# A change to a kernel

A Trainium2 kernel in Tile for eight cores. Each change is traced through the code before it is run; then its result is given, and at the end why.

## The inputs

From the reference program:

~~~python
kernel_name = 'mk_adj_preln_d1_adj_128_044989'
_drawn_inputs = setup_float32
def setup_float32(seed: int = 0):
    np.random.seed(seed)
    _w = jnp.asarray
    def _rec_inputs():
        import jax
        import jax.numpy as jnp
        _gk = jax.random.key(0)
        x = -0.003407 + 1.001 * jax.random.normal(jax.random.fold_in(_gk, 1), (3327, 128), jnp.float32)
        _a = jax.random.bernoulli(jax.random.fold_in(_gk, 2), 0.00240457, (3327, 3327))
        _a = jnp.logical_or(_a, jnp.swapaxes(_a, -1, -2))
        _a = jnp.logical_or(_a, jnp.eye(3327, dtype=bool))
        _af = _a.astype(jnp.float32)
        _af = _af * jax.random.uniform(jax.random.fold_in(_gk, 3), (3327, 3327), jnp.float32, 0.05, 5.06092)
        adj = _af
        return x, adj
    x, adj = _rec_inputs()
    def _L0_gnn_setup():
        import jax, jax.numpy as jnp
        import numpy as np
        N = 1024
        D = 128
        H = 8
        key = jax.random.key(0)
        ks = jax.random.split(key, 7)
        s = (D * H) ** (-0.5)
        return {'x': jax.random.normal(ks[0], (N, D), dtype=jnp.float32), 'spatial_encoding': jax.random.normal(ks[1], (N, N), dtype=jnp.float32), 'edge_encoding': jax.random.normal(ks[2], (N, N), dtype=jnp.float32), 'Wq': jax.random.normal(ks[3], (D * H, D), dtype=jnp.float32) * s, 'Wk': jax.random.normal(ks[4], (D * H, D), dtype=jnp.float32) * s, 'Wv': jax.random.normal(ks[5], (D * H, D), dtype=jnp.float32) * s, 'Wo': jax.random.normal(ks[6], (D, D * H), dtype=jnp.float32) * s}
    _L0_gnn_all = _L0_gnn_setup()
    _L0_gnn_in = {k: v for k, v in _L0_gnn_all.items() if k in ('Wq', 'Wk', 'Wv', 'Wo', )}
    del _L0_gnn_all
    return {
        "x": x,
        "adj": adj,
        "L0_gnn_Wq": _L0_gnn_in["Wq"],
        "L0_gnn_Wk": _L0_gnn_in["Wk"],
        "L0_gnn_Wv": _L0_gnn_in["Wv"],
        "L0_gnn_Wo": _L0_gnn_in["Wo"],
    }
def setup_float32(seed=0):
    import zlib
    import numpy as np
    out = dict(_drawn_inputs(seed))
    spreads = {}
    factors = {'L0_gnn_Wq': 8.0, 'L0_gnn_Wk': 8.0}
    for name, (base, spread) in spreads.items():
        noise = np.random.default_rng([zlib.crc32(name.encode()), seed]).standard_normal(out[name].shape)
        drawn = base * np.exp(spread * noise) if base else spread * noise
        out[name] = jnp.asarray(drawn.astype(out[name].dtype))
    for name, factor in factors.items():
        out[name] = (out[name] * factor).astype(out[name].dtype)
    return out
def setup_inputs():
    return {k: jnp.asarray(v).astype(jnp.bfloat16) for k, v in setup_float32(0).items()}
~~~

## The kernel

This version passes the check below.

~~~python
import concourse.bass as bass
import concourse.tile as tile
from concourse import mybir
BF = mybir.dt.bfloat16
F32 = mybir.dt.float32
ACTF = mybir.ActivationFunctionType
ALU = mybir.AluOpType
AX = mybir.AxisListType
N = 3327
NP = 3328
D = 128
NB = 26
GN = 4
NQ = NP // GN
J = NQ // 104
CH = 416
NCH = NQ // CH
HL = 64
NQUAD = HL // 4
RT = 13
EB = 11
LIMIT = 60.0
HS = N * 8
TILE = 131072
SEGS = [(4 * q * HS // TILE, min(RT, (4 * (q + 1) * HS + 519) // TILE + 1)) for q in range(NQUAD)]
SCALE = 128.0 ** -0.5
def input_shard_spec():
    return {}
def kernel(tc, ins, outs):
    nc = tc.nc
    x, adj = ins["x"], ins["adj"]
    Wq, Wk, Wv, Wo = (ins["L0_gnn_W" + c] for c in "qkvo")
    out = outs[0]
    def geo(eng):
        pid = eng.partition_id()
        return pid // 4, pid % 4
    hg_s, ng_s = geo(nc.sync)
    hg_g, ng_g = geo(nc.gpsimd)
    from contextlib import ExitStack
    PE, ACT, DVE = mybir.EngineType.PE, mybir.EngineType.Activation, mybir.EngineType.DVE
    with ExitStack() as st0:
        cp = st0.enter_context(tc.sbuf_pool(name="const", bufs=1))
        dp = st0.enter_context(tc.tile_pool(name="dram", bufs=1, space=bass.MemoryType.DRAM))
        st = st0.enter_context(ExitStack())
        ps = st.enter_context(tc.psum_pool(name="ps", bufs=1))
        wp = st.enter_context(tc.sbuf_pool(name="work", bufs=2))
        ap_ = st.enter_context(tc.sbuf_pool(name="apool", bufs=3))
        st_adj = ExitStack()
        adjp = st_adj.enter_context(tc.sbuf_pool(name="adjp", bufs=5))
        ms = st0.enter_context(ExitStack())
        ms.enter_context(tc.manual_schedule(
            engines={PE, ACT, DVE, mybir.EngineType.Pool, mybir.EngineType.SP}))
        def sc_tile(shape, dt):
            return ps.tile(shape, dt, tag="sc", bufs=2, name="sc")
        def misc_tile(shape, dt):
            return ps.tile(shape, dt, tag="misc", bufs=1, name="misc")
        def a_tile():
            return ap_.tile([128, 12, CH], BF, tag="A", name="A")
        seg = [{c: dp.tile([(t1 - t0) * TILE + 40960], BF, name="seg%d%s" % (i, c)) for c in "qkv"}
               for i, (t0, t1) in enumerate(SEGS)]
        full = {c: dp.tile([RT * TILE + 40960], BF, name="full" + c) for c in "qkv"}
        oflat = dp.tile([(RT + 1) * TILE], BF, name="oflat")
        mtab = dp.tile([4], F32, name="mtab")
        xs = cp.tile([128, RT, D], BF, name="xs")
        xsrc = x[bass.ds(hg_s * 1663, RT * 128), :].rearrange("(t p) d -> p t d", p=128)
        wts = {}
        def load_w(c, w):
            wn = wp.tile([128, 8, D], BF, name="wn", bufs=4)
            nc.sync.dma_start(wn[:], w[:, :].rearrange("(p t) d -> p t d", p=128))
            wts[c] = wn
        def load_adj(j, an, pad=-30000.0, fill=False, eng=nc.gpsimd):
            r0 = ng_s * NQ + j
            eng.memset(an[0:104, N:NP], pad)
            if j < J - 1:
                nc.sync.dma_start(an[0:104, 0:N], adj[bass.ds(r0, 104, 8), :])
            else:
                nc.sync.dma_start(an[0:96, 0:N], adj[bass.ds(r0, 96, 8), :])
                nc.sync.dma_start(an[96:103, 0:N], adj[bass.ds(r0 + 96 * 8, 7, 8), :])
                nc.sync.dma_start(an[103:104, 0:N], adj[bass.ds((ng_s * 3327 + 2) // 4 + 831, 1), :])
            if fill:
                nc.sync.dma_start(an[104:112, 0:N], adj[0:8, :])
                nc.sync.dma_start(an[104:112, N:NP], adj[0:8, 0:1])
            return an
        def ad_tile(shape):
            return adjp.tile(shape, BF, tag="ad", name="ad")
        nc.sync.dma_start(xs[:, 0:2, :], xsrc[:, 0:2, :])
        load_w("k", Wk)
        load_w("q", Wq)
        identb = cp.tile([128, 128], BF, name="identb")
        identf = cp.tile([128, 128], F32, name="identf")
        nc.gpsimd.memset(identf[:], 0.0)
        nc.gpsimd.affine_select(out=identf[:], in_=identf[:], compare_op=ALU.not_equal, fill=1.0,
                                base=0, pattern=[[-1, 128]], channel_multiplier=1)
        eps = cp.tile([128, 1], F32, name="eps")
        nc.vector.memset(eps[:], 1e-5)
        nc.vector.tensor_copy(identb[:], identf[:])
        an_pro = [a_tile()[:].rearrange("p a b -> p (a b)") for j in range(3)]
        an_pro.append(wp.tile([128, NB, 128], BF, name="KT")[:].rearrange("p a b -> p (a b)"))
        load_adj(0, an_pro[0])
        load_w("v", Wv)
        load_adj(1, an_pro[1])
        load_adj(2, an_pro[2], fill=True)
        Kp = cp.tile([128, NB, 4, 32], BF, name="Kp")
        Qp = cp.tile([112, J, 4, 32], BF, name="Qp")
        Vp = [cp.tile([128, NB, 4, 32], BF, name="Vp%d" % i) for i in range(2)]
        nc.gpsimd.memset(Kp[:], 0.0)
        nc.gpsimd.memset(Qp[:], 0.0)
        nc.gpsimd.memset(Vp[0][:], 0.0)
        nc.gpsimd.memset(Vp[0][:, :, :, 8:9], 1.0)
        mv = cp.tile([128, RT, 2], F32, name="mv")
        rstd = cp.tile([128, RT, 1], F32, name="rstd")
        hT = cp.tile([128, RT * 128], BF, name="hT")
        def ln_stat(t):
            s6 = wp.tile([128, 6], F32, name="s6")
            nc.vector.bn_stats(s6[:], xs[:, t, :])
            nc.vector.bn_aggr(mv[:, t, :], s6[:])
        def ln_rstd(t0, t1):
            sd = wp.tile([128, RT, 1], F32, name="sd")
            nc.scalar.activation(sd[:, t0:t1, :], mv[:, t0:t1, 1:2], ACTF.Sqrt, bias=eps[:])
            nc.vector.reciprocal(rstd[:, t0:t1, :], sd[:, t0:t1, :])
        def ln_apply(t, h):
            nc.vector.tensor_scalar(h, xs[:, t, :], mv[:, t, 0:1], rstd[:, t, :], ALU.subtract, ALU.mult)
        WT = {}
        side = [0]
        def side_tile(shape, dt):
            side[0] += 1
            return misc_tile(shape, dt) if side[0] % 2 else ps.tile(shape, dt, tag="av", bufs=1, name="avp")
        def prep_w(c):
            pt = side_tile([128, 1024], BF)
            for t in range(8):
                nc.tensor.transpose(pt[:, t * 128:(t + 1) * 128], wts[c][:, t, :], identb[:])
            wt = cp.tile([128, 8, 128], BF, name="WT" + c)
            nc.vector.tensor_copy(wt[:], pt[:].rearrange("d (t p) -> d t p", t=8))
            WT[c] = wt[:].rearrange("d t p -> d p t")
        def store_rows(t, c, sb, which):
            for i, (t0, t1) in enumerate(SEGS):
                if t0 <= t < t1 and i in which:
                    nc.sync.dma_start(seg[i][c][(t - t0) * TILE:(t - t0 + 1) * TILE]
                                      .rearrange("(p f) -> p f", p=128), sb[:])
        def store_full(t, c, sb):
            nc.sync.dma_start(full[c][t * TILE:(t + 1) * TILE].rearrange("(p f) -> p f", p=128), sb[:])
        qk2 = {c: cp.tile([128, 128, 1], F32, name="max2" + c) for c in "qk"}
        for c in "qk":
            nc.gpsimd.memset(qk2[c][:], 0.0)
        def norms(c, sb):
            n2 = wp.tile([128, 128, 1], F32, name="n2", bufs=4)
            for u in range(2):
                sq = wp.tile([128, 64, 8], F32, name="sq", bufs=1)
                v = sb[:, u * 512:(u + 1) * 512].rearrange("p (n c) -> p n c", c=8)
                nc.gpsimd.tensor_tensor(sq[:], v, v, ALU.mult)
                for w in (4, 2):
                    nc.gpsimd.tensor_tensor(sq[:, :, 0:w], sq[:, :, 0:w], sq[:, :, w:2 * w], ALU.add)
                nc.gpsimd.tensor_tensor(n2[:, u * 64:(u + 1) * 64, :], sq[:, :, 0:1], sq[:, :, 1:2], ALU.add)
            return lambda: nc.vector.tensor_tensor(qk2[c][:], qk2[c][:], n2[:], ALU.max)
        def flush_upds():
            for upd in upds:
                upd()
            upds.clear()
            yield "free"
        def project(t, c):
            sb = wp.tile([128, 1024], BF, name="pj", bufs=3)
            for u in range(2):
                pp = misc_tile([128, 512], F32)
                nc.tensor.matmul(pp[:], hT[:, t * 128:(t + 1) * 128], WT[c][:, u * 64:(u + 1) * 64, :],
                                 start=True, stop=True)
                yield "dve"
                nc.vector.tensor_copy(sb[:, u * 512:(u + 1) * 512], pp[:])
                if u == 0:
                    yield "pe"
            store_rows(t, c, sb, range(NQUAD))
            store_full(t, c, sb)
            proj_done.add((t, c))
            if c in "qk":
                upds.append(norms(c, sb))
        proj_done = set((0, c) for c in "kqv")
        def project0(c):
            sb = wp.tile([128, 8, D], BF, name="wn", bufs=4)[:].rearrange("p t d -> p (t d)")
            for u in range(2):
                pp = side_tile([128, 512], F32)
                nc.tensor.matmul(pp[:], hT[:, 0:128], WT[c][:, u * 64:(u + 1) * 64, :], start=True, stop=True)
                (nc.vector.tensor_copy if u == 0 else nc.scalar.copy)(sb[:, u * 512:(u + 1) * 512], pp[:])
            store_rows(0, c, sb, [0])
            return sb
        def store0_rest(c):
            store_rows(0, c, sb0[c], range(1, NQUAD))
            store_full(0, c, sb0[c])
        def heads_view(t, base, rows, parts):
            return (t[bass.ds(base, 4 * HS)].rearrange("(a r) -> a r", a=4)[:, 0:rows * 8]
                    .rearrange("a (p f) -> p a f", p=parts))
        class Prep:
            def __init__(self, q):
                self.q = q
                self.base = hg_s * 512 + (4 * q * HS - SEGS[q][0] * TILE)
                self.KT = wp.tile([128, NB, 128], BF, name="KT")
                self.QT = wp.tile([128, J, 112], BF, name="QT")
                self.kn = wp.tile([128, 4, 208], BF, name="kn")
                self.vn = wp.tile([128, 4, 208], BF, name="vn")
                self.qn = wp.tile([104, 4, J * 8], BF, name="qn")
                self.vp = Vp[q % 2]
            def load_kv(self, c, dst):
                for a in range(4):
                    nc.sync.dma_start(dst[:, a, :], seg[self.q][c][bass.ds(self.base + a * HS, NP * 8)]
                                      .rearrange("(p f) -> p f", p=128))
            def load_k(self):
                self.load_kv("k", self.kn)
            def load_q(self):
                nc.sync.dma_start(self.qn[:], heads_view(seg[self.q]["q"], self.base + ng_s * (NQ * 8), NQ, 104))
            def load_v(self):
                self.load_kv("v", self.vn)
            def pads(self):
                nc.gpsimd.tensor_copy(Kp[:, :, :, 0:8], self.kn[:].rearrange("p a (b c) -> p b a c", c=8))
                nc.gpsimd.tensor_copy(Qp[0:104, :, :, 0:8], self.qn[:].rearrange("p a (b c) -> p b a c", c=8))
            def transposes(self):
                nc.sync.dma_start_transpose(self.KT[:], Kp[:].rearrange("p b a c -> p (b a c)"))
                nc.sync.dma_start_transpose(self.QT[:], Qp[:].rearrange("p b a c -> p (b a c)"))
            def transposes_pe(self):
                pt = sc_tile([128, 3, 1024], BF)
                for b in range(24):
                    nc.tensor.transpose(pt[:, b // 8, (b % 8) * 128:(b % 8 + 1) * 128],
                                        Kp[:, b].rearrange("p a c -> p (a c)"), identb[:])
                for g in range(3):
                    nc.vector.tensor_copy(self.KT[:, 8 * g:8 * g + 8, :],
                                          pt[:, g, :].rearrange("p (b k) -> p b k", k=128))
                pt = sc_tile([128, 2, 1024], BF)
                for b in range(24, NB):
                    nc.tensor.transpose(pt[:, 0, (b - 24) * 128:(b - 23) * 128],
                                        Kp[:, b].rearrange("p a c -> p (a c)"), identb[:])
                for j in range(J):
                    nc.tensor.transpose(pt[:, 1, j * 112:(j + 1) * 112],
                                        Qp[:, j].rearrange("p a c -> p (a c)"), identb[0:112, 0:112])
                nc.vector.tensor_copy(self.QT[:], pt[:, 1, 0:J * 112].rearrange("p (j q) -> p j q", q=112))
                nc.vector.tensor_copy(self.KT[:, 24:NB, :], pt[:, 0, 0:256].rearrange("p (b k) -> p b k", k=128))
            def pad_v(self):
                nc.gpsimd.tensor_copy(self.vp[:, :, :, 0:8], self.vn[:].rearrange("p a (b c) -> p b a c", c=8))
        def quad_prep(q):
            p = Prep(q)
            p.load_k()
            p.load_q()
            p.load_v()
            p.pads()
            p.transposes()
            p.pad_v()
            return p.KT, p.QT, p.vp
        E = cp.tile([128, NB, NQ], BF, name="E")
        def early_perm(j):
            anp = ad_tile([112, NB, 128])
            r = 104 if j < 2 else 112
            nc.vector.tensor_copy(anp[0:r], an_pro[j][0:r, 0:NP].rearrange("p (m b) -> p b m", b=NB))
            return anp
        def early_E(j, anp):
            pt = sc_tile([128, 3, 1024], BF)
            for b in range(NB):
                nc.tensor.transpose(pt[:, b // 9, (b % 9) * 104:(b % 9 + 1) * 104], anp[0:104, b, :],
                                    identb[0:104, 0:104])
            for g in range(3):
                nb = min(9, NB - 9 * g)
                nc.scalar.activation(E[:, 9 * g:9 * g + nb, j * 104:(j + 1) * 104],
                                     pt[:, g, 0:nb * 104].rearrange("p (b q) -> p b q", b=nb),
                                     ACTF.Exp, scale=2.0)
        def late_load(j):
            an = load_adj(j, ad_tile([112, NP]), fill=True, eng=nc.vector)
            yield
            anp = ad_tile([112, NB, 128])
            nc.vector.tensor_copy(anp[:], an[:].rearrange("p (m b) -> p b m", b=NB))
            et_load(j, anp)
        def et_load(j, anp):
            ets[j] = ad_tile([128, NB, 112])
            nc.sync.dma_start_transpose(ets[j][:], anp[:].rearrange("p b m -> p (b m)"))
        def late_exp(j, g):
            nb = min(9, NB - g)
            nc.scalar.activation(E[:, g:g + nb, j * 104:(j + 1) * 104], ets[j][:, g:g + nb, 0:104],
                                 ACTF.Exp, scale=2.0)
        late = {2: [lambda: next(lgen[4], 0)], 6: [lambda: next(lgen[5], 0)], 7: [lambda: next(lgen[6])],
                13: [lambda: next(lgen[6], 0), lambda: next(lgen[7])], 20: [lambda: next(lgen[7], 0)]}
        for j, i0 in ((4, 10), (5, 14), (6, 20), (7, 29)):
            for n in range(3):
                late.setdefault(i0 + n, []).append(lambda j=j, n=n: late_exp(j, 9 * n))
        h01 = wp.tile([128, 2, D], BF, name="h01", bufs=1)
        ln_stat(0)
        ln_stat(1)
        ln_rstd(0, 2)
        for t in range(2):
            ln_apply(t, h01[:, t, :])
        pt0 = sc_tile([128, 256], BF)
        for t in range(2):
            nc.tensor.transpose(pt0[:, t * 128:(t + 1) * 128], h01[:, t, :], identb[:])
        nc.vector.tensor_scalar_max(hT[:, 0:256], pt0[:], 0.0)
        prep_w("k")
        prep_w("q")
        sb0 = {"k": project0("k")}
        sb0["q"] = project0("q")
        load_adj(3, an_pro[3], fill=True)
        anp0 = early_perm(0)
        p0 = Prep(0)
        p0.load_k()
        p0.load_q()
        early_E(0, anp0)
        anp1 = early_perm(1)
        anp2 = early_perm(2)
        prep_w("v")
        early_E(1, anp1)
        ets = {}
        et_load(2, anp2)
        anp3 = early_perm(3)
        sb0["v"] = project0("v")
        p0.pads()
        et_load(3, anp3)
        p0.load_v()
        p0.transposes_pe()
        upds = [norms(c, sb0[c]) for c in "qk"]
        for j in (2, 3):
            for g in range(0, NB, 9):
                late_exp(j, g)
        p0.pad_v()
        prepped = p0.KT, p0.QT, p0.vp
        lgen = {j: late_load(j) for j in range(4, J)}
        next(lgen[4])
        next(lgen[5])
        zt = cp.tile([128, 128], BF, name="zt")
        nc.vector.memset(zt[:], 0.0)
        for c in "kqv":
            store0_rest(c)
        for c in "qkv":
            n = (SEGS[-1][1] - SEGS[-1][0]) * TILE
            nc.sync.dma_start(seg[-1][c][n:n + 1024].rearrange("(p f) -> p f", p=8), zt[0:8, :])
            nc.sync.dma_start(full[c][RT * TILE:RT * TILE + 1024].rearrange("(p f) -> p f", p=8), zt[0:8, :])
        nc.gpsimd.memset(Vp[1][:], 0.0)
        nc.gpsimd.memset(Vp[1][:, :, :, 8:9], 1.0)
        nc.sync.dma_start(xs[:, 2:, :], xsrc[:, 2:, :])
        wo_n = wp.tile([128, 8, 128], BF, name="wn", bufs=4)
        nc.sync.dma_start(wo_n[:], Wo[:, :].rearrange("p (t k) -> p t k", t=8))
        m4 = cp.tile([1, 4], F32, name="m4")
        nc.gpsimd.memset(m4[:], 1.0)
        nc.gpsimd.memset(m4[:, 3:4], 0.0)
        qmask = cp.tile([104, J], F32, name="qmask")
        nc.gpsimd.memset(qmask[:], 1.0)
        def setup_rest():
            nc.gpsimd.dma_start(mtab[:].rearrange("(o f) -> o f", o=1), m4[:])
            nc.gpsimd.dma_start(qmask[103:104, J - 1:J], mtab[bass.ds(ng_g, 1)].rearrange("(o f) -> o f", o=1))
            yield
            for t in range(RT + 1):
                nc.gpsimd.dma_start(oflat[t * TILE:(t + 1) * TILE].rearrange("(p r f) -> p r f", p=128, f=128),
                                    zt[:].unsqueeze(1).broadcast_to([128, 8, 128]))
                if t % 4 == 3:
                    yield
        def prep_wo():
            pt = misc_tile([128, 1024], BF)
            for t in range(8):
                nc.tensor.transpose(pt[:, t * 128:(t + 1) * 128], wo_n[:, t, :], identb[:])
                if t % 4 == 3:
                    yield "pe" if t == 3 else "dve"
            nc.vector.tensor_copy(WTo[:], pt[:].rearrange("p (t d) -> p t d", t=8))
        WTo = cp.tile([128, 8, 128], BF, name="WTo")
        ysend = cp.tile([128, EB * 128 + 8], BF, name="ysend")
        ylast = cp.tile([128, RT - EB, 128], BF, name="ylast")
        groups = []
        for q in range(NQUAD):
            for c in range(NCH):
                for m0 in range(0, NB, 3):
                    nm = min(3, NB - m0)
                    for g0 in range(0, 4 * nm, 3):
                        groups.append((q, c, m0, nm, g0, min(3, 4 * nm - g0)))
        osbs = {}
        stored = set()
        ydone = set()
        tail = None
        def finish_unit(q, c, avp):
            avs = wp.tile([128, CH], F32, name="avs")
            nc.vector.tensor_copy(avs[:], avp[:])
            yield "pe"
            pt = misc_tile([104, 4, 128], F32)
            for s in range(2):
                nc.tensor.transpose(pt[:, s, :], avs[:, s * 104:(s + 1) * 104], identf[:])
            yield "pe"
            for s in range(2, 4):
                nc.tensor.transpose(pt[:, s, :], avs[:, s * 104:(s + 1) * 104], identf[:])
            yield "dve"
            osb = osbs[q]
            pv = pt[:].rearrange("p s (a c) -> p s a c", a=4)
            rec = wp.tile([104, 4, 4, 1], F32, name="rec")
            nc.vector.reciprocal(rec[:], pv[:, :, :, 8:9])
            nc.vector.tensor_tensor(rec[:], rec[:],
                                    qmask[:, 4 * c:4 * c + 4].unsqueeze(2).unsqueeze(3).broadcast_to([104, 4, 4, 1]),
                                    ALU.mult)
            nc.vector.tensor_tensor(osb[:, :, 4 * c:4 * c + 4, :].rearrange("p a j c -> p j a c"),
                                    pv[:, :, :, 0:8], rec[:].broadcast_to([104, 4, 4, 8]), ALU.mult)
            if c == NCH - 1:
                eng, hg, ng = (nc.sync, hg_s, ng_s) if q >= NQUAD - 2 else (nc.gpsimd, hg_g, ng_g)
                eng.dma_start(heads_view(oflat, hg * 512 + 4 * q * HS + ng * (NQ * 8), NQ, 104),
                              osb[:].rearrange("p a j c -> p a (j c)"))
                stored.add(q)
        def proj_out(k, last=False):
            OT = wp.tile([128, 8, 128], BF, name="OT")
            src = oflat[k * TILE:(k + 1) * TILE].rearrange("(p f) -> p f", p=128)
            if last:
                O = wp.tile([128, 1024], BF, name="O", bufs=1)
                nc.sync.dma_start(O[:], src)
                yield "wait"
                yield "pe"
                pt = misc_tile([128, 1024], BF)
                for t in range(8):
                    nc.tensor.transpose(pt[:, t * 128:(t + 1) * 128], O[:, t * 128:(t + 1) * 128], identb[:])
                    if t == 3:
                        yield "pe"
                yield "dve"
                nc.vector.tensor_copy(OT[:], pt[:].rearrange("p (t r) -> p t r", t=8))
            else:
                nc.sync.dma_start_transpose(OT[:], src)
                yield "wait"
            yield "pe"
            py = misc_tile([128, 128], F32)
            for t in range(8):
                nc.tensor.matmul(py[:], OT[:, t, :], WTo[:, t, :], start=(t == 0), stop=(t == 7))
                if t == 3:
                    yield "pe"
            yield "dve"
            nc.vector.tensor_copy(ysend[:, k * 128:(k + 1) * 128] if k < EB else ylast[:, k - EB, :], py[:])
            ydone.add(k)
        def hT_rest():
            for t in range(2, RT):
                ln_stat(t)
                if t % 2:
                    yield "free"
            ln_rstd(2, RT)
            yield "hold"
            hall = wp.tile([128, RT - 2, D], BF, name="hall", bufs=1)
            for t in range(2, RT):
                ln_apply(t, hall[:, t - 2, :])
                if t % 3 == 0:
                    yield "free"
            nc.vector.tensor_scalar_max(hall[:], hall[:], 0.0)
            nc.sync.dma_start_transpose(hT[:, 256:].rearrange("d (t r) -> d t r", r=128),
                                        hall[:].rearrange("p t d -> p (t d)"))
            yield "hold"
        amax = cp.tile([128, 4 * J], F32, name="amax")
        nc.gpsimd.memset(amax[:], 0.0)
        ftab = dp.tile([384], F32, name="ftab")
        nc.gpsimd.memset(ysend[:, EB * 128:], 0.0)
        def adj_stat(j):
            an = load_adj(j, ad_tile([112, NP]), pad=0.0)
            yield "wait"
            for n in range(4):
                yield "slow"
                nc.vector.tensor_reduce(amax[0:104, 4 * j + n:4 * j + n + 1], an[0:104, 832 * n:832 * (n + 1)],
                                        AX.X, ALU.max, apply_absolute_value=True)
        def make_flag():
            st3 = cp.tile([128, 3], F32, name="st3")
            for n, c in enumerate("qk"):
                nc.vector.tensor_reduce(st3[:, n:n + 1], qk2[c][:, :, 0], AX.X, ALU.max)
            nc.vector.tensor_reduce(st3[:, 2:3], amax[:], AX.X, ALU.max)
            yield "free"
            nc.gpsimd.dma_start(ftab[:].rearrange("(p f) -> p f", f=3), st3[:])
            row = wp.tile([128, 64, 8], F32, name="sq", bufs=1)[0:1].rearrange("o a b -> o (a b)")[:, 0:384]
            nc.gpsimd.dma_start(row, ftab[:].rearrange("(o f) -> o f", o=1))
            yield "wait"
            m3 = cp.tile([1, 3, 1], F32, name="m3")
            nc.vector.tensor_reduce(m3[:, :, 0], row.rearrange("o (p f) -> o f p", f=3), AX.X, ALU.max)
            lim = cp.tile([1, 1], F32, name="lim")
            nc.vector.tensor_scalar(lim[:], m3[:, 2, :], -2.0, LIMIT, ALU.mult, ALU.add)
            nc.vector.tensor_scalar_max(lim[:], lim[:], 0.0)
            yield "free"
            nc.vector.tensor_tensor(lim[:], lim[:], lim[:], ALU.mult)
            qk = cp.tile([1, 1], F32, name="qk")
            nc.vector.tensor_scalar(qk[:], m3[:, 0, :], SCALE, None, ALU.mult)
            nc.vector.tensor_scalar(m3[:, 1, :], m3[:, 1, :], SCALE, None, ALU.mult)
            yield "free"
            nc.vector.tensor_tensor(qk[:], qk[:], m3[:, 1, :], ALU.mult)
            nc.vector.tensor_tensor(ysend[0:1, EB * 128:EB * 128 + 1], qk[:], lim[:], ALU.is_ge)
        def early_exchange():
            st_adj.close()
            fp = st.enter_context(tc.sbuf_pool(name="fin", bufs=1))
            every = fp.tile([128, 8, EB * 128 + 8], BF, name="every")
            with tc.collective(replica_groups=[list(range(8))], shared_outs=[every[:]], sems=1) as cc:
                (recv,) = cc.sems
                cc.remote_dma_broadcast_einops(every[:], ysend[:], remote_sem=recv, repeat="R p f -> S p R f")
                cc.wait_inc(recv, 16, acquire=[every[:]])
            ev = every[:, :, 0:EB * 128].rearrange("p r (k d) -> p r k d", d=128)
            xr = fp.tile([128, 2, EB, 128], BF, name="xr")
            xb = fp.tile([128, 2, 2, 128], BF, name="xb")
            for hg in range(2):
                r0 = 1663 * hg
                nc.sync.dma_start(xr[:, hg], x[r0:r0 + EB * 128, :].rearrange("(t p) d -> p t d", p=128))
                nc.sync.dma_start(xb[:, hg], x[r0 + EB * 128:r0 + RT * 128, :].rearrange("(t p) d -> p t d", p=128))
            e0 = fp.tile([1, 128], F32, name="e0")
            nc.gpsimd.tensor_tensor(e0[:], ev[0:1, 4, 0, :], ev[0:1, 5, 0, :], ALU.add)
            nc.gpsimd.tensor_tensor(e0[:], e0[:], ev[0:1, 6, 0, :], ALU.add)
            nc.gpsimd.tensor_tensor(e0[:], e0[:], ev[0:1, 7, 0, :], ALU.add)
            e127 = fp.tile([128, 128], F32, name="e127")
            nc.gpsimd.memset(e127[:], 0.0)
            nc.gpsimd.dma_start(e127[127:128, :], e0[:])
            for hg in range(2):
                for k0 in range(0, EB, 4):
                    kn_ = min(4, EB - k0)
                    acc = fp.tile([128, 4, 128], F32, name="acc", bufs=1)[:, 0:kn_, :]
                    xk = xr[:, hg, k0:k0 + kn_, :]
                    nc.gpsimd.tensor_tensor(acc, xk, ev[:, 4 * hg, k0:k0 + kn_, :], ALU.add)
                    for r in range(1, 4):
                        nc.gpsimd.tensor_tensor(xk if r == 3 else acc, acc, ev[:, 4 * hg + r, k0:k0 + kn_, :], ALU.add)
            x12 = fp.tile([128, 2, 2, 128], F32, name="x12")
            nc.gpsimd.tensor_copy(x12[:], xb[:])
            nc.gpsimd.tensor_tensor(x12[:, 0, 1, :], x12[:, 0, 1, :], e127[:], ALU.add)
            return fp, xr, x12, every
        def early_out(xr):
            nc.sync.dma_start(out[0:EB * 128, :].rearrange("(t p) d -> p t d", p=128), xr[:, 0])
            nc.sync.dma_start(out[1664:1791, :], xr[1:128, 1, 0, :])
            nc.sync.dma_start(out[1791:1663 + EB * 128, :].rearrange("(t p) d -> p t d", p=128), xr[:, 1, 1:])
        from collections import deque
        lane = deque()
        lane2 = deque()
        state = {"cur": None, "gap": 0, "cur2": None, "ready2": 0}
        waiting = deque()
        fin = deque()
        class Task:
            def __init__(self, gen, ready=0):
                self.gen, self.need, self.ready = gen, "pe", ready
        def run_one(i, pe_ok, force=False):
            cur = state["cur"]
            if fin and (cur is None or cur.need in ("wait", "free", "slow", "hold")):
                if cur is not None:
                    (waiting if cur.need == "wait" else lane).appendleft(cur)
                cur = state["cur"] = fin.popleft()
            if cur is not None and cur.need == "wait" and cur.ready > i and not force:
                waiting.append(cur)
                cur = state["cur"] = None
            if cur is None:
                if waiting and (waiting[0].ready <= i or force or not lane):
                    cur = waiting.popleft()
                elif lane:
                    cur = lane.popleft()
                else:
                    return
                if not isinstance(cur, Task):
                    cur = Task(cur)
                state["cur"] = cur
            if not force and (i < max(cur.ready, state["gap"]) or (cur.need in ("pe", "slow") and not pe_ok)):
                return
            try:
                prev = cur.need
                cur.need = next(cur.gen)
                if prev == "pe" and cur.need == "dve":
                    cur.need = next(cur.gen)
                    prev = "dve"
                cur.ready = i + (8 if cur.need in ("wait", "hold") else 3 if cur.need == "slow" else 1)
            except StopIteration:
                state["cur"] = None
                prev = "dve"
            if prev == "dve":
                state["gap"] = i + 3
        def run_two(i):
            if state["cur2"] is None:
                if not lane2:
                    return
                state["cur2"] = lane2.popleft()
            if i < state["ready2"]:
                return
            try:
                next(state["cur2"])
                state["ready2"] = i + 3
            except StopIteration:
                state["cur2"] = None
        def drain_lane(i, upto=None):
            while (state["cur"] is not None or lane or fin or waiting) and (upto is None or not upto <= proj_done):
                run_one(i, True, True)
        pend_mul, pend_av = deque(), deque()
        done_k = 0
        A = avp = None
        ops = {0: prepped}
        LAG = 3
        def emit_av(q, c, m, Atile, ml, av_t):
            vp = ops[q][2]
            for a in range(4):
                nc.tensor.matmul(av_t[32 * a:32 * a + 32, :], vp[:, m, a, :], Atile[:, 4 * ml + a, :],
                                 start=(m == 0), stop=(m == NB - 1), tile_position=(0, 32 * a))
        def emit_mul(i, args):
            q, c, m, Atile, ml, _ = args
            Am = Atile[:, 4 * ml:4 * ml + 4, :]
            nc.vector.tensor_tensor(Am, Am, E[:, m:m + 1, c * CH:c * CH + CH].broadcast_to([128, 4, CH]), ALU.mult)
            pend_av.append((i, args))
        for i, (q, c, m0, nm, g0, gn) in enumerate(groups):
            if m0 == 0 and g0 == 0:
                avp = ps.tile([128, CH], F32, tag="av", bufs=1, name="avp")
                if c == 0:
                    osbs[q] = wp.tile([104, 4, J, 8], BF, name="osb")
                    if q:
                        lane.append(flush_upds())
                    if q == 0:
                        for cc in "kqv":
                            lane.append(project(1, cc))
                        lane.append(flush_upds())
                    if 0 < q < RT - 2:
                        for cc in "kqv":
                            lane.append(project(q + 2, cc))
                    if 2 <= q < 2 + J:
                        lane.append(adj_stat(q - 2))
                    if q == 12:
                        lane.append(make_flag())
                    if q == 0:
                        lane.append(prep_wo())
                        lane2.append(setup_rest())
                    if q == 0:
                        pass
                elif q + 1 < NQUAD:
                    drain_lane(i, {(t, cc) for t in range(*SEGS[q + 1]) for cc in "kqv"})
                    ops[q + 1] = quad_prep(q + 1)
                    if q == 0:
                        lane.append(hT_rest())
                        for cc in "kqv":
                            lane.append(project(2, cc))
            while done_k < RT - 1 and (TILE * (done_k + 1) - 1) // (4 * HS) in stored:
                lane.append(proj_out(done_k, q >= NQUAD - 2))
                done_k += 1
            if q == NQUAD - 1 and tail is None and (len(ydone) >= EB or c == 1):
                if c == 1:
                    drain_lane(i)
                tail = early_exchange()
            if q == NQUAD - 1 and c == 1 and m0 == 18 and g0 == 0:
                early_out(tail[1])
                anyf = cp.tile([1, 1], F32, name="anyf")
                nc.vector.tensor_reduce(anyf[:], tail[3][0:1, :, EB * 128], AX.X, ALU.max)
                anyi = cp.tile([1, 1], mybir.dt.int32, name="anyi")
                nc.vector.tensor_copy(anyi[:], anyf[:])
            if g0 == 0:
                A = a_tile()
            KT, QT, _ = ops[q]
            sc = sc_tile([128, 3, 512], F32)
            for s in range(gn):
                m, a = m0 + (g0 + s) // 4, (g0 + s) % 4
                nc.tensor.matmul(sc[:, s, 0:CH], KT[32 * a:32 * a + 32, m, :],
                                 QT[32 * a:32 * a + 32, 4 * c:4 * c + 4, 0:104], start=True, stop=True)
            nc.scalar.activation(A[:, g0:g0 + gn, :], sc[:, 0:gn, 0:CH], ACTF.Exp, scale=SCALE)
            for f in late.pop(i, []):
                f()
            if i > 20:
                run_two(i)
            had_av = False
            while pend_av and pend_av[0][0] <= i - LAG:
                _, args = pend_av.popleft()
                emit_av(*args)
                had_av = True
                if args[2] == NB - 1:
                    f = finish_unit(args[0], args[1], args[5])
                    next(f)
                    fin.append(Task(f, i + 3))
            run_one(i, not had_av)
            while pend_mul:
                emit_mul(i - 1, pend_mul.popleft())
            for ml in range(nm):
                if g0 <= 4 * ml + 3 < g0 + gn:
                    pend_mul.append((q, c, m0 + ml, A, ml, avp))
        while pend_mul:
            emit_mul(i, pend_mul.popleft())
        while pend_av:
            _, args = pend_av.popleft()
            emit_av(*args)
        drain_lane(i)
        for _ in finish_unit(NQUAD - 1, NCH - 1, avp):
            pass
        while done_k < RT:
            for _ in proj_out(done_k, True):
                pass
            done_k += 1
        fp, xr, x12, every = tail
        every2 = fp.tile([128, 8, (RT - EB) * 128], BF, name="every2")
        with tc.collective(replica_groups=[list(range(8))], shared_outs=[every2[:]], sems=1) as cc:
            (recv,) = cc.sems
            cc.remote_dma_broadcast_einops(every2[:], ylast[:].rearrange("p k d -> p (k d)"),
                                           remote_sem=recv, repeat="R p f -> S p R f")
            cc.wait_inc(recv, 16, acquire=[every2[:]])
        fin2 = fp.tile([128, 2, 2, 128], BF, name="fin2")
        for hg in range(2):
            pt = misc_tile([128, 256], F32) if hg else ps.tile([128, 256], F32, tag="av", bufs=1, name="avp")
            for r in range(4):
                nc.tensor.matmul(pt[:], identb[:], every2[:, 4 * hg + r, :], start=(r == 0), stop=(r == 3))
            nc.vector.tensor_tensor(fin2[:, hg], x12[:, hg], pt[:].rearrange("p (k d) -> p k d", d=128), ALU.add)
            r0 = 1663 * hg + EB * 128
            nc.sync.dma_start(out[r0:r0 + 256, :].rearrange("(t p) d -> p t d", p=128), fin2[:, hg])
        ms.close()
        st.close()
        unsafe = nc.values_load(anyi[0:1, 0:1], min_val=0, max_val=1)
        with tc.If(unsafe > 0):
            with ExitStack() as fst:
                fs = fst.enter_context(tc.sbuf_pool(name="fsb", bufs=1))
                fps = fst.enter_context(tc.psum_pool(name="fps", bufs=2))
                KT = fs.tile([128, NB, 128], BF, name="fKT")
                QT = fs.tile([128, J, 104], BF, name="fQT")
                vp = Vp[0]
                def turn(dst, srcs):
                    for b0 in range(0, len(srcs), 8):
                        part = srcs[b0:b0 + 8]
                        rows = part[0].shape[0]
                        pt = fps.tile([128, 8, 128], BF, name="ft")
                        for n, sb in enumerate(part):
                            nc.tensor.transpose(pt[:, n, 0:rows], sb, identb[0:rows, 0:rows])
                        nc.vector.tensor_copy(dst[:, b0:b0 + len(part), :], pt[:, 0:len(part), 0:rows])
                with tc.For_i(0, NQUAD, 1) as iq:
                    base = hg_s * 512 + iq * (4 * HS)
                    kn = fs.tile([128, 4, 208], BF, name="fkn")
                    vn = fs.tile([128, 4, 208], BF, name="fvn")
                    qn = fs.tile([104, 4, J * 8], BF, name="fqn")
                    for a in range(4):
                        for c, dst in (("k", kn), ("v", vn)):
                            nc.sync.dma_start(dst[:, a, :], full[c][bass.ds(base + a * HS, NP * 8)]
                                              .rearrange("(p f) -> p f", p=128))
                    nc.sync.dma_start(qn[:], heads_view(full["q"], base + ng_s * (NQ * 8), NQ, 104))
                    nc.vector.tensor_copy(Kp[:, :, :, 0:8], kn[:].rearrange("p a (b c) -> p b a c", c=8))
                    nc.vector.tensor_copy(Qp[0:104, :, :, 0:8], qn[:].rearrange("p a (b c) -> p b a c", c=8))
                    nc.vector.tensor_copy(vp[:, :, :, 0:8], vn[:].rearrange("p a (b c) -> p b a c", c=8))
                    turn(KT, [Kp[:, b].rearrange("p a c -> p (a c)") for b in range(NB)])
                    turn(QT, [Qp[0:104, j].rearrange("p a c -> p (a c)") for j in range(J)])
                    osb = fs.tile([104, 4, J, 8], BF, name="fosb")
                    for j in range(J):
                        an = load_adj(j, fs.tile([112, NP], BF, name="fan"))
                        anp = an[0:104].rearrange("p (m b) -> p b m", b=NB)
                        for a in range(4):
                            S = fs.tile([104, NB, 128], F32, name="fS")
                            for b0 in range(0, NB, 4):
                                n = min(4, NB - b0)
                                pt = fps.tile([104, 4, 128], F32, name="fs")
                                nc.tensor.matmul(pt[:, 0:n, :], QT[32 * a:32 * a + 32, j, :],
                                                 KT[32 * a:32 * a + 32, b0:b0 + n, :], start=True, stop=True)
                                nc.vector.scalar_tensor_tensor(S[:, b0:b0 + n, :], pt[:, 0:n, :], SCALE / 2,
                                                               anp[:, b0:b0 + n, :], ALU.mult, ALU.add)
                            mx = fs.tile([104, 1], F32, name="fmx")
                            nc.vector.tensor_reduce(mx[:], S[:], AX.XY, ALU.max)
                            nc.vector.tensor_scalar(mx[:], mx[:], -2.0, None, ALU.mult)
                            P = fs.tile([104, NB, 128], BF, name="fP")
                            nc.scalar.activation(P[:], S[:], ACTF.Exp, bias=mx[:], scale=2.0)
                            PT = fs.tile([128, NB, 104], BF, name="fPT")
                            turn(PT, [P[:, b, :] for b in range(NB)])
                            po = fps.tile([104, 16], F32, name="fo")
                            for b in range(NB):
                                nc.tensor.matmul(po[:, 0:9], PT[:, b, :], vp[:, b, a, 0:9],
                                                 start=(b == 0), stop=(b == NB - 1))
                            rc = fs.tile([104, 1], F32, name="frc")
                            nc.vector.reciprocal(rc[:], po[:, 8:9])
                            nc.vector.tensor_tensor(rc[:], rc[:], qmask[:, j:j + 1], ALU.mult)
                            nc.vector.tensor_scalar(osb[:, a, j, :], po[:, 0:8], rc[:], None, ALU.mult)
                    nc.sync.dma_start(heads_view(oflat, base + ng_s * (NQ * 8), NQ, 104),
                                      osb[:].rearrange("p a j c -> p a (j c)"))
                fy = fs.tile([128, RT, 128], BF, name="fy")
                for k in range(RT):
                    O = fs.tile([128, 1024], BF, name="fO")
                    nc.sync.dma_start(O[:], oflat[k * TILE:(k + 1) * TILE].rearrange("(p f) -> p f", p=128))
                    OT = fs.tile([128, 8, 128], BF, name="fOT")
                    turn(OT, [O[:, t * 128:(t + 1) * 128] for t in range(8)])
                    py = fps.tile([128, 128], F32, name="fo")
                    for t in range(8):
                        nc.tensor.matmul(py[:], OT[:, t, :], WTo[:, t, :], start=(t == 0), stop=(t == 7))
                    nc.vector.tensor_copy(fy[:, k, :], py[:])
                fev = fs.tile([128, 8, RT * 128], BF, name="fev")
                with tc.collective(replica_groups=[list(range(8))], shared_outs=[fev[:]], sems=1) as cc:
                    (recv,) = cc.sems
                    cc.remote_dma_broadcast_einops(fev[:], fy[:].rearrange("p k d -> p (k d)"),
                                                   remote_sem=recv, repeat="R p f -> S p R f")
                    cc.wait_inc(recv, 16, acquire=[fev[:]])
                ev = fev[:].rearrange("p r (k d) -> p r k d", d=128)
                ed = fs.tile([1, 4, 128], BF, name="fed")
                nc.sync.dma_start(ed[:], ev[127:128, 0:4, RT - 1, :])
                for hg in range(2):
                    r0 = 1663 * hg
                    xf = fs.tile([128, RT, 128], BF, name="fx")
                    nc.sync.dma_start(xf[:], x[r0:r0 + RT * 128, :].rearrange("(t p) d -> p t d", p=128))
                    acc = fs.tile([128, RT, 128], F32, name="facc")
                    nc.vector.tensor_tensor(acc[:], xf[:], ev[:, 4 * hg], ALU.add)
                    for r in range(1, 4):
                        nc.vector.tensor_tensor(acc[:], acc[:], ev[:, 4 * hg + r], ALU.add)
                    if hg == 1:
                        for r in range(4):
                            nc.vector.tensor_tensor(acc[0:1, 0, :], acc[0:1, 0, :], ed[:, r, :], ALU.add)
                    fo = fs.tile([128, RT, 128], BF, name="fout%d" % hg)
                    nc.vector.tensor_copy(fo[:], acc[:])
                    if hg == 0:
                        nc.sync.dma_start(out[0:1536, :].rearrange("(t p) d -> p t d", p=128), fo[:, 0:12, :])
                        nc.sync.dma_start(out[1536:1663, :], fo[0:127, 12, :])
                    else:
                        nc.sync.dma_start(out[1663:3327, :].rearrange("(t p) d -> p t d", p=128), fo[:])
~~~

## The check

Each version is built for the chip and then run in the instruction-level simulator with its race detector on. The run must end, and the outputs must be finite and agree with the reference within bounds. A version can fail by a data race, a semaphore race, a deadlock, NaN or inf, wrong values, a read of memory that it has not written, or a refusal by the build. The simulator fills memory that was never written with NaN and refuses most reads of bytes that still belong to an earlier tile. Tile gives a tile its slot at its first write; tiles of one tag take their slots in the order in which the code first writes them, while other ready work may be reordered; a deadlock over slots is found when the kernel is built.

## Change 1, to the kernel above

~~~diff
--- before.py
+++ after.py
@@ -316,14 +316,14 @@
         lgen = {j: late_load(j) for j in range(4, J)}
         next(lgen[4])
         next(lgen[5])
-        zt = cp.tile([128, 128], BF, name="zt")
+        zt = cp.tile([128, 256], BF, name="zt")
         nc.vector.memset(zt[:], 0.0)
         for c in "kqv":
             store0_rest(c)
         for c in "qkv":
             n = (SEGS[-1][1] - SEGS[-1][0]) * TILE
-            nc.sync.dma_start(seg[-1][c][n:n + 1024].rearrange("(p f) -> p f", p=8), zt[0:8, :])
-            nc.sync.dma_start(full[c][RT * TILE:RT * TILE + 1024].rearrange("(p f) -> p f", p=8), zt[0:8, :])
+            nc.sync.dma_start(seg[-1][c][n:n + 1024].rearrange("(p f) -> p f", p=8), zt[0:8, 0:128])
+            nc.sync.dma_start(full[c][RT * TILE:RT * TILE + 1024].rearrange("(p f) -> p f", p=8), zt[0:8, 0:128])
         nc.gpsimd.memset(Vp[1][:], 0.0)
         nc.gpsimd.memset(Vp[1][:, :, :, 8:9], 1.0)
         nc.sync.dma_start(xs[:, 2:, :], xsrc[:, 2:, :])
@@ -337,12 +337,10 @@
         def setup_rest():
             nc.gpsimd.dma_start(mtab[:].rearrange("(o f) -> o f", o=1), m4[:])
             nc.gpsimd.dma_start(qmask[103:104, J - 1:J], mtab[bass.ds(ng_g, 1)].rearrange("(o f) -> o f", o=1))
-            yield
             for t in range(RT + 1):
-                nc.gpsimd.dma_start(oflat[t * TILE:(t + 1) * TILE].rearrange("(p r f) -> p r f", p=128, f=128),
-                                    zt[:].unsqueeze(1).broadcast_to([128, 8, 128]))
-                if t % 4 == 3:
-                    yield
+                nc.gpsimd.dma_start(oflat[t * TILE:(t + 1) * TILE].rearrange("(p r f) -> p r f", p=128, f=256),
+                                    zt[:].unsqueeze(1).broadcast_to([128, 4, 256]))
+                yield
         def prep_wo():
             pt = misc_tile([128, 1024], BF)
             for t in range(8):
@@ -422,7 +420,7 @@
                 if t % 2:
                     yield "free"
             ln_rstd(2, RT)
-            yield "hold"
+            yield "brief"
             hall = wp.tile([128, RT - 2, D], BF, name="hall", bufs=1)
             for t in range(2, RT):
                 ln_apply(t, hall[:, t - 2, :])
@@ -540,7 +538,7 @@
                 if prev == "pe" and cur.need == "dve":
                     cur.need = next(cur.gen)
                     prev = "dve"
-                cur.ready = i + (8 if cur.need in ("wait", "hold") else 3 if cur.need == "slow" else 1)
+                cur.ready = i + (8 if cur.need in ("wait", "hold") else 2 if cur.need == "brief" else 3 if cur.need == "slow" else 1)
             except StopIteration:
                 state["cur"] = None
                 prev = "dve"
@@ -595,6 +593,9 @@
                     if q == 12:
                         lane.append(make_flag())
                     if q == 0:
+                        lane.append(hT_rest())
+                        for cc in "kqv":
+                            lane.append(project(2, cc))
                         lane.append(prep_wo())
                         lane2.append(setup_rest())
                     if q == 0:
@@ -603,9 +604,7 @@
                     drain_lane(i, {(t, cc) for t in range(*SEGS[q + 1]) for cc in "kqv"})
                     ops[q + 1] = quad_prep(q + 1)
                     if q == 0:
-                        lane.append(hT_rest())
-                        for cc in "kqv":
-                            lane.append(project(2, cc))
+                        pass
             while done_k < RT - 1 and (TILE * (done_k + 1) - 1) // (4 * HS) in stored:
                 lane.append(proj_out(done_k, q >= NQUAD - 2))
                 done_k += 1
@@ -630,7 +629,7 @@
             nc.scalar.activation(A[:, g0:g0 + gn, :], sc[:, 0:gn, 0:CH], ACTF.Exp, scale=SCALE)
             for f in late.pop(i, []):
                 f()
-            if i > 20:
+            if i > 42:
                 run_two(i)
             had_av = False
             while pend_av and pend_av[0][0] <= i - LAG:
~~~

### Trace

1. The diff, hunk by hunk.
- `zt` grows from `[128, 128]` to `[128, 256]` bf16 in pool `const`. The six tail stores take `zt[0:8, 0:128]`.
- `setup_rest` loses its first yield. Its DRAM zero fill of `oflat` uses `f=256` with a `[128, 4, 256]` broadcast, and it yields after every `t`.
- `hT_rest` yields "brief" where it yielded "hold" after `ln_rstd`; `run_one` gives "brief" a delay of 2.
- `hT_rest()` and the three `project(2, cc)` move from q=0, c=1 to q=0, c=0, ahead of `prep_wo`. They touch `hall`, `hT`, `pj`, `n2` and PSUM tag `misc`.
- `run_two` starts at i=43 instead of i=21.

2. Shapes of the fill. `oflat[t * TILE:(t + 1) * TILE]` holds 131072 elements, and 131072 / (128 * 256) = 4, so the destination is `[128, 4, 256]`, the shape of the source. The zero step is on the source. The Trainium skill's DMA page allows a source to repeat, and each destination element is named once. `nc.vector.memset(zt[:], 0.0)` covers all 256 columns before any read. Each tail store moves 8 * 128 = 1024 elements, as its destination asks.

3. Does every zero fill precede the result store to the same bytes? Each (q, c) has 8 * 4 + 3 = 35 groups, so q=0 ends at i=69. `run_two` steps at 43, 46, ..., which puts t=0 at 43, t=1 at 46 and t=13 at 82. The q=0 store comes from `finish_unit(0, 1)`, born at about i=72. It writes at most elements 0 to 106464 + 511, inside tile 0, which was zeroed at 43. The q=1 store, near i=145, touches tiles 0 and 1. The last store needs tile 13 at most, zeroed at 82. The accesses go through the tile `oflat`, so Tile orders the write pairs. `proj_out(0)` needs q=1 in `stored` and comes later still.

4. Is `qmask` read before its DMA? For c=0, `finish_unit` is born at i=37 and reads `qmask[:, 0:4]` a few groups later, around the DMA at i=43. The DMA writes `qmask[103:104, 7:8]`, which is disjoint, and the memset to 1.0 precedes the loop. Columns 4 to 7 are first read for c=1, after i=72. The value is right in both.

5. Does the moved `project(2, cc)` read `hT` before it is written? The lane order is project(1) three times, flush, `hT_rest`, project(2) three times, `prep_wo`. Project(2) reads `hT[:, 256:384]`, which is written by `nc.sync.dma_start_transpose(hT[:, 256:]...`. That task is finished in program order before project(2) starts, and a Tile wait covers the DMA. `xs[:, 2:, :]` is loaded before the loop on sync. The transpose shares the sync stream with the others, so no second transposing stream appears.

6. Can the slots of `n2` (four) or `misc` (one) tie a knot? The `n2` users are sb0 k and q, then project(1) k and q, which makes four. `flush_upds` follows them in the lane and emits their readers before project(2) writes the fifth and sixth. The next flush is at q=1. A `misc` tile is held only across "pe" or "dve", where `fin` cannot preempt. At "brief" `fin` does not preempt either, but `cur.ready` is i + 2 and "brief" needs no `pe_ok`, so the task advances.

7. `drain_lane` at i=35 asks for t in `range(*SEGS[1])` = 0, 1; SEGS[2] = (1, 3) asks for t=2 at q=1, c=1. Both are in the lane by then. `prep_wo` now follows project(2) but precedes any `proj_out` in the lane. `lane2` finishes near i=85 of 1120.

8. Space. `zt` takes 256 more bytes per partition, so is the total near the limit? The peak is after `early_exchange`, when `adjp` (5 * 6656 = 33280) is replaced by `fin` while `const`, `work` and `apool` stay open.
- `fin`: every 22656, xr 5632, xb 1024, e0 512, e127 512, acc 2048, x12 2048, every2 4096, fin2 1024; together 39552.
- `apool`: 3 * 9984 = 29952.
- `work`: wn 8192, KT 13312, n2 2048, sq 2048, pj 6144, QT 3584, kn 3328, vn 3328, qn 1024, h01 512, avs 3328, osb 1024, rec 128, OT 4096, O 2048, hall 2816, which is 56960; s6 and sd rounded to 32 bytes add 64 + 128, giving 57152.
- `const` before the change: xs 3328, identb 256, identf 512, Kp 6656, Qp 2048, Vp 13312, hT 3328, WT 6144, max2 1024, E 43264, zt 256, WTo 2048, ysend 2832 rounded to 2848, ylast 512, which is 85536. The small ones rounded to 32 (eps 32, mv 128, rstd 64, m4 32, qmask 32, amax 128, st3, m3, lim, qk, anyf, anyi at 32 each) add 608, giving 86144.

9. The sum before the change is 86144 + 57152 + 29952 + 39552 = 212800. The Trainium skill's SBUF page gives 224 KiB active less 16 KiB of descriptor scratch, about 208 KiB, which is 212992. So the kernel above fits with 192 bytes to spare. After the change the sum is 213056, over by 64.

10. How firm is that? Tile pads each SBUF tile to 32 bytes per partition, the rounding used here. Without rounding the total would be 85896 + 256 + 57112 + 29952 + 39552 = 212768, and would fit. The page writes the 208 with "≈", so some doubt remains. Bytes the builder itself reserves could only shrink the room. Before `early_exchange`, with `adjp`, the sum is 206784 and fits; the conditional fallback runs after `st.close()` and is far smaller.

11. Weighing. Order, values, slots and shapes all close. The one place that does not close is the `fin` pool: 64 bytes too many with the stated padding. The forecast is a refusal by the build for lack of SBUF space, with real doubt because the margin is so thin.

Verdict before the run: the build refuses it (chance of passing: 40 in 100).

### Result

The version was refused by the build.

~~~text
ValueError: Not enough space for pool "fin" with 38.625 kb per partition, max_allocated=0 in MemoryType.SB. There was 38.40625 kb per partition left
Pool allocated at kernel.py:557
~~~

## Trying a fix

Steps 8 to 11 found this fault. The message asks 38.625 kb (39552 bytes) for `fin` with 38.40625 kb (39328) left: short by 224, not 64. The added 256 bytes of `zt` turn 32 spare bytes into that. The repair must free `zt` before `fin` opens.

~~~diff
--- before.py
+++ after.py
@@ -317,5 +317,5 @@
         next(lgen[4])
         next(lgen[5])
-        zt = cp.tile([128, 256], BF, name="zt")
+        zt = adjp.tile([128, 256], BF, name="zt", bufs=1)
         nc.vector.memset(zt[:], 0.0)
         for c in "kqv":
~~~

Leaving `const` frees 512 bytes, so `fin` has 39840 for 39552. In `adjp` the tile adds 512 to 33280, giving 33792, still below `fin`. Its own name and `bufs=1` keep it out of the `ad` slots. The last fill is issued at i=82, long before `st_adj.close()`, and Tile orders the reuse by `every`. The wide fill stays. The remaining risk is the moved `hT_rest`, whose order this build never reached. Chance of passing: 86 in 100.

The patched version passed the check.

The pass confirms that `fin` fits once `zt` sits in `adjp`, and that the moved `hT_rest` keeps a working order in the check; it was not run on a chip. The patch cures the fault for the check and gives up no part of the change. "The repair must free `zt`" is too narrow: freeing any 224 bytes among the pools open beside `fin`, or in `fin` itself, would meet the shortage.

## Why change 1 failed

The message and the patch that passed give the rule: a late pool must fit in what the pools still open beside it leave, and closed pools do not count. The old `zt` was small enough for `const`, `work`, `apool` and `fin` to fit together. Even with `st_adj.close()` run before `fin` opens, only a margin of 32 bytes was left.

On a chip. The build refuses this version, so no program exists and nothing reaches a chip.

The trace in hindsight. The forecast was right. Step 8 decided it: it names the peak, its need of `fin` matches the message exactly, and no other hunk alters a pool's size.

Step 9, "192 bytes to spare": the margin was 32. Step 9, "over by 64", and step 11, "64 bytes too many": it was 224. The printed tiles recount to the trace's sum, so 160 bytes lie in something the printed lines do not show; measuring against a full 212992 was a guess about the builder.

Step 3, "elements 0 to 106464 + 511": the last index is 512 + 3 * 6656 + 3 * 26616 + 6655 = 106983, still in tile 0.

The result settles step 10's doubt that an unrounded total might fit. The order questions of steps 3 to 7 could not run in the refused version. The patched version keeps those hunks and passed, which bears their conclusions out together, with no hunk tested alone.

To carry over. When a constant tile grows even by 256 bytes, add up every pool open at the moment the largest late pool opens, in bytes, and treat a margin of a few hundred bytes against the nominal capacity as unproven.
